# A change to a kernel

A Trainium2 kernel in raw Bass. Each change is traced through the code before it is run; then its result is given, and at the end why.

## The inputs

The reference program's inputs, by name, type and shape:

~~~text
x: float32 [500, 256]
src: int32 [16500]
dst: int32 [16500]
edge_attr_128: float32 [16500, 128]
edge_attr_64: float32 [16500, 64]
edge_weight: float32 [16500]
L0_gnn_w1: float32 [256, 64]
L0_gnn_b1: float32 [64]
L0_gnn_kw1: float32 [128, 32]
L0_gnn_kb1: float32 [32]
L0_gnn_kw2: float32 [32, 4160]
L0_gnn_kb2: float32 [4160]
L0_gnn_w2: float32 [64, 256]
L0_gnn_b2: float32 [256]
L0_gnn_g_in: float32 [256]
L0_gnn_be_in: float32 [256]
L0_gnn_m_in: float32 [256]
L0_gnn_v_in: float32 [256]
L0_gnn_g_msg: float32 [64]
L0_gnn_be_msg: float32 [64]
L0_gnn_m_msg: float32 [64]
L0_gnn_v_msg: float32 [64]
L0_gnn_g_upd: float32 [64]
L0_gnn_be_upd: float32 [64]
L0_gnn_m_upd: float32 [64]
L0_gnn_v_upd: float32 [64]
L0_gnn_g_out: float32 [256]
L0_gnn_be_out: float32 [256]
L0_gnn_m_out: float32 [256]
L0_gnn_v_out: float32 [256]
L1_gnn_Wq: float32 [256, 256]
L1_gnn_bq: float32 [256]
L1_gnn_Wk: float32 [256, 256]
L1_gnn_bk: float32 [256]
L1_gnn_Wv: float32 [256, 256]
L1_gnn_bv: float32 [256]
L1_gnn_We: float32 [64, 256]
L1_gnn_be: float32 [256]
L1_gnn_bias: float32 [256]
~~~

## The kernel

This version passes the check below. Parts that the changes do not touch are left out, as marked.

~~~python
import concourse.bass as bass
from concourse import mybir
from contextlib import ExitStack
N, E = 500, 16500
D, DE0, DE1 = 256, 128, 64
H0, KH = 64, 32
HEADS, C = 8, 32
EPS = 1e-5
P = 128
NB, NP = 4, 125
A = 2
STEPS = -(-E // (P * A * 2))
GR = 2 * STEPS
CH = GR * A
EP = CH * P
GE = A * P
WIN = 6
WIN1 = 16
R1 = 2 * WIN1
KI = KH + 1
SEGS = 3
SEG = STEPS // SEGS
IPS = KI // SEG
XW = KI * WIN
CS = CH * WIN
ROUNDS = -(-N // WIN)
SC = CS // SEGS
PC = 99
NPC = CS // PC
VECS0 = ["g_in", "be_in", "m_in", "v_in", "g_out", "be_out", "m_out", "v_out", "b2"]
VECS1 = ["bq", "bk", "bv", "be", "bias"]
assert N == NB * NP and SC <= 512 and CS % PC == 0 and SEG * SEGS == STEPS and IPS * SEG == KI and A * (XW + WIN) <= 512
F = mybir.dt.float32
FR = mybir.dt.float32r
I32 = mybir.dt.int32
ALU = mybir.AluOpType
ACT = mybir.ActivationFunctionType
AX = mybir.AxisListType.X
class Chain:
    def __init__(self, eng, sem):
        self.eng, self.sem, self.n = eng, sem, 0
# ... lines 42 to 47 left out
    def link(self, ins):
        self(ins)
        self.wait()
def ds(start, size):
    return bass.ds(start, size)
def normalised(nc, eng, ch, sqrt_in, sqrt_done, tiles, xin, hout, n, ready=None):
# ... lines 54 to 63 left out
    last = nc.vector.tensor_scalar(hout[:, :, :], hout[:, :, :], 0.0, None, ALU.max)
# ... lines 65 to 75 left out
def build(nc, a, out):
    mtab = nc.dram_tensor("mtab", [N, 2 * H0], F, kind="Internal").ap()
    qtab = nc.dram_tensor("qtab", [N, D], F, kind="Internal").ap()
    ktab = nc.dram_tensor("ktab", [N + WIN1, 2 * D], F, kind="Internal").ap()
    vtab = nc.dram_tensor("vtab", [N + WIN1, 2 * D], F, kind="Internal").ap()
    eh_d = nc.dram_tensor("eh_d", [P, GR, GE], F, kind="Internal").ap()
    src_d = nc.dram_tensor("src_d", [EP], F, kind="Internal").ap()
    dst_d = nc.dram_tensor("dst_d", [EP], F, kind="Internal").ap()
    lo_i_d = nc.dram_tensor("lo_i_d", [CH], I32, kind="Internal").ap()
    lo_d = nc.dram_tensor("lo_d", [CH], F, kind="Internal").ap()
    span_d = nc.dram_tensor("span_d", [CH], F, kind="Internal").ap()
    node_d = nc.dram_tensor("node_d", [CS], F, kind="Internal").ap()
    ctx = ExitStack()
    with ctx:
        def sb(name, shape, dt=F, c=ctx):
            return c.enter_context(nc.sbuf_tensor(name, shape, dt))
# ... lines 92 to 94 left out
        psum = ctx.enter_context(nc.psum_tensor("psum", [P, 8, 512], F))
        s.psum = psum
        s.ps = [psum[:, i, :] for i in range(8)]
        s.ident = sb("ident", [P, P])
        s.xres = sb("xres", [NP, NB, D])
        s.src_i = sb("src_i", [P, CH], I32)
# ... lines 101 to 116 left out
        s.kb1 = sb("kb1", [KH, 1])
        s.kw1 = sb("kw1", [P, KH])
# ... lines 119 to 130 left out
def stage_nodes0(nc, a, s, mtab, lo_d, lo_i_d, span_d, node_d, src_d, dst_d, ktab, vtab):
    with ExitStack() as ctx:
        def sb(name, shape, dt=F):
            return ctx.enter_context(nc.sbuf_tensor(name, shape, dt))
        def sem(name):
            return ctx.enter_context(nc.semaphore(name))
# ... lines 137 to 164 left out
        hi = sb("hi", [STEPS, C4])
# ... lines 166 to 200 left out
        def _(sp):
            sp.dma_start(s.h[:, :, :], a["x"].rearrange("(b p) d -> p b d", p=NP)).then_inc(x_in, 16)
            sp.dma_start(vec[:, :, :].rearrange("p a d -> p (a d)"), a["vecs0"].to_broadcast([NP, len(VECS0) * D])).then_inc(vec_in, 16)
            sp.dma_start(small[:, :, :].rearrange("p a d -> p (a d)"), a["msg_vecs"].to_broadcast([NP, 5 * H0])).then_inc(vec_in, 16)
            sp.dma_start(up[:, :], a["upd_vecs"]).then_inc(vec_in, 16)
            sp.dma_start(w1[:, :, :], a["w1"].rearrange("(k p) j -> p k j", p=P)).then_inc(weights_in, 16)
            sp.dma_start(s.w2s[:, :], a["w2"]).then_inc(weights_in, 16)
            sp.dma_start(s.w[:, :], a["w_pc"]).then_inc(edge_in, 16)
            sp.wait_ge(rows_ready, 1)
            sp.dma_start(dst_d.rearrange("(g a) -> g a", a=C4 * P), drf[:, :, :].rearrange("g a e -> g (a e)")).then_inc(rows_out, 16)
            sp.dma_start(src_d.rearrange("(g a) -> g a", a=C4 * P), srf[:, :, :].rearrange("g a e -> g (a e)")).then_inc(rows_out, 16)
            sp.dma_start(ktab[N:, :], zero[:, :]).then_inc(rows_out, 16)
            sp.dma_start(vtab[N:, :], zero[:, :]).then_inc(rows_out, 16)
            sp.wait_ge(rows_out, 64)
            sp.wait_ge(m_ready, 1)
            sp.dma_start(mtab.rearrange("(b p) d -> p b d", p=NP), Mt[:, :, :].bitcast(F)).then_inc(m_out, 16)
            sp.wait_ge(m_out, 16)
        @block.scalar
        def _(act):
            act.dma_start(dr[:, :, :], a["dst_rows"]).then_inc(dst_in, 16)
            act.dma_start(sr[:, :, :], a["src_rows"]).then_inc(dst_in, 16)
            act.dma_start(s.src_i[:, :], a["src_pc"]).then_inc(edge_in, 16)
            act.dma_start(dst_i[:, :], a["dst_pc"]).then_inc(edge_in, 16)
            act.dma_start(s.kw1[:, :], a["kw1"]).then_inc(edge_in, 16)
            act.dma_start(s.kb1[:, :], a["kb1"]).then_inc(edge_in, 16)
            act.dma_start(s.T[0:H0, :, :], a["T"]).then_inc(edge_in, 16)
            act.dma_start(s.T[H0:P, :, :], a["T"]).then_inc(edge_in, 16)
            act.dma_start(s.T0[:, :], a["T0"]).then_inc(edge_in, 16)
            act.wait_ge(win_ready, 1)
            act.dma_start(lo_d.rearrange("(g a) -> g a", a=C4), lo[:, :]).then_inc(win_out, 16)
            act.dma_start(lo_i_d.rearrange("(g a) -> g a", a=C4), lo_i[:, :]).then_inc(win_out, 16)
            act.dma_start(span_d.rearrange("(g a) -> g a", a=C4), span[:, :]).then_inc(win_out, 16)
            act.dma_start(node_d.rearrange("(g a) -> g a", a=C4 * WIN), nodes[:, :, :].rearrange("g a w -> g (a w)")).then_inc(win_out, 16)
            act.wait_ge(win_out, 64)
            act.dma_start(lob[:, :], lo_d.rearrange("(o c) -> o c", o=1).to_broadcast([P, CH])).then_inc(win_in, 16)
            act.dma_start(s.lo_i[:, :], lo_i_d.rearrange("(o c) -> o c", o=1)).then_inc(win_in, 16)
            act.dma_start(spans[:, :], span_d.rearrange("(o c) -> o c", o=1)).then_inc(win_in, 16)
            act.dma_start(s.node[:, :], node_d.rearrange("(q j) -> q j", j=NPC)).then_inc(win_in, 16)
            act.wait_ge(sqrt_in, 1)
            act.activation(vr[:, :], vv[:, :], ACT.Sqrt).then_inc(sqrt_done, 1)
            act.activation(upt[:, 0:1], upt[:, 1:2], ACT.Sqrt).then_inc(sqrt_done, 1)
            act.wait_ge(sqrt_in, 2)
            act.activation(s.rs[:, :], s.var[:, :], ACT.Sqrt).then_inc(sqrt_done, 1)
            act.wait_ge(hT_done, 2)
            for k in range(2):
                act.activation(s.hT[:, k, :, :].rearrange("p b n -> p (b n)"), s.ps[k][:, 0:N], ACT.Copy).then_inc(hT_ready, 1)
        @block.gpsimd
        def _(pl):
            ch = Chain(pl, pool)
            ch(nc.gpsimd.memset(s.ident[:, :], 0.0))
            ch(nc.gpsimd.iota(s.iota_n[:, :], pattern=[[1, N]], base=0, channel_multiplier=0, allow_small_or_imprecise_dtypes=True))
            ch(nc.gpsimd.iota(s.iota_w[:, :], pattern=[[1, WIN]], base=0, channel_multiplier=0, allow_small_or_imprecise_dtypes=True))
            ch(nc.gpsimd.iota(s.nodeid[:, :], pattern=[[NP, NB]], base=0, channel_multiplier=1, allow_small_or_imprecise_dtypes=True))
            ch(nc.gpsimd.iota(slot_i[:, :], pattern=[[0, 1]], base=0, channel_multiplier=1))
            ch(nc.gpsimd.memset(zero[:, :], 0.0))
            ch.wait()
            ch(nc.gpsimd.affine_select(out=s.ident[:, :], in_=s.ident[:, :], compare_op=ALU.not_equal, fill=1.0,
                                       base=0, pattern=[[-1, P]], channel_multiplier=1))
        @block.vector
        def _(ve):
# ... lines 261 to 271 left out
            nc.vector.tensor_tensor(nodes[:, :, :], lo[:, :].unsqueeze(2).to_broadcast([STEPS, C4, WIN]),
                                    s.iota_w[0:STEPS, :].unsqueeze(1).to_broadcast([STEPS, C4, WIN]), ALU.add).then_inc(win_ready, 1)
            nc.vector.tensor_copy(lox[:, :, :], lo[:, :].unsqueeze(2).to_broadcast([STEPS, C4, R1])).then_inc(lox_ready, 1)
            ch.link(nc.vector.tensor_scalar(slot_i[:, :], slot_i[:, :], R1 - 1, 1, ALU.bitwise_and, ALU.logical_shift_right))
# ... lines 276 to 331 left out
        def _(pe):
            pe.wait_ge(pool, 7)
            pe.wait_ge(lox_ready, 1)
            nc.tensor.transpose(s.ps[3][:, 0:STEPS], lox[:, :, :].rearrange("g a r -> g (a r)"), s.ident[0:STEPS, 0:STEPS]).then_inc(wn_done, 1)
            pe.wait_ge(h_ready, 1)
            for k in range(2):
                for b in range(NB):
                    last = nc.tensor.transpose(s.ps[k][:, b * NP:(b + 1) * NP], s.h[:, b, k * P:(k + 1) * P], s.ident[0:NP, 0:NP])
                last.then_inc(hT_done, 1)
            pe.wait_ge(weights_in, 32)
            pe.wait_ge(hT_ready, 2)
            for b in range(NB):
                for k in range(2):
                    last = nc.tensor.matmul(s.ps[2][0:NP, b * H0:(b + 1) * H0], s.hT[:, k, b, :], w1[:, k, :],
                                            start=(k == 0), stop=(k == 1))
            last.then_inc(mm_done, 1)
def stage_edges0(nc, a, s, mtab, eh_d):
    with ExitStack() as ctx:
        def sb(name, shape, dt=F):
            return ctx.enter_context(nc.sbuf_tensor(name, shape, dt))
        def sem(name):
            return ctx.enter_context(nc.semaphore(name))
        def two(f, name, *args):
            return [f(f"{name}{u}", *args) for u in range(2)]
        ea = two(sb, "ea", [P, 2, GE])
        hi = two(sb, "ehi", [P, GE])
        eh = two(sb, "eh", [P, GE], FR)
        idx = two(sb, "idx", [P, A], I32)
        mg = two(sb, "mg", [P, A, 2 * H0], FR)
        hidT = two(sb, "hidT", [KH, GE])
        wh = two(sb, "wh", [P, A, KI])
        wp = two(sb, "wp", [P, 2, A, KI])
        mask = two(sb, "mask", [P, A, WIN])
        X = two(sb, "X", [P, A, 2, KI, WIN], FR)
        Ts = sb("Ts", [P, IPS, H0])
        BT = sb("BT", [P, KI, CS])
        CT = sb("CT", [KI, CS])
        UT = sb("UT", [H0, CS])
        U = sb("U", [PC, NPC, H0])
        sel = sb("sel", [PC, NPC, N])
        ea_in = two(sem, "ea_in")
        eh_out = two(sem, "eh_out")
        mg_in = [[sem(f"mg_in{u}{c}") for c in range(A)] for u in range(2)]
        idx_ready = sem("idx_ready")
        hidT_done = sem("hidT_done")
        hidT_kept = sem("hidT_kept")
# ... lines 378 to 383 left out
        bt_done = sem("bt_done")
        bt_kept = sem("bt_kept")
# ... lines 386 to 388 left out
        ut_kept = sem("ut_kept")
# ... lines 390 to 393 left out
        round_done = sem("round_done")
        waited = sem("waited0")
        waited_act = sem("waited0_act")
        block = ctx.enter_context(nc.Block())
        FREE = 2
        YW = XW + WIN
        def rounds(eng):
            return eng.value_load(s.rounds[0:1, 0:1], min_val=0, max_val=ROUNDS - 1) + 1
        @block.sync
        def _(sp):
            with sp.Fori(0, rounds(sp)) as r:
                with sp.Fori(0, STEPS) as t:
                    for u in range(2):
                        g = t * 2 + u
                        sp.wait_ge(hidT_done, r * GR + g + 1)
                        sp.wait_ge(eh_ready, r * GR + g + 1)
                        sp.dma_start(ea[u][:, :, :].rearrange("p a e -> p (a e)"), a["ea"][:, ds(g * (2 * GE), 2 * GE)]).then_inc(ea_in[u], 16)
        @block.gpsimd
        def _(pl):
            with pl.Fori(0, rounds(pl)) as r:
                with pl.Fori(0, STEPS) as t:
                    for u in range(2):
                        g = t * 2 + u
                        pl.wait_ge(bt_done, (r * GR + g) * A + A)
                        pl.wait_ge(idx_ready, r * GR + g + 1)
                        pl.sem_inc(waited, 1)
                        for c in range(A):
                            pl.indirect_dma_start(mg[u][:, c, :].bitcast(F), None, mtab, bass.IndirectOffsetOnAxis(idx[u][:, c:c + 1], 0))\
                              .then_inc(mg_in[u][c], 16)
        @block.tensor
        def _(pe):
            pe.sem_inc(hidT_done, FREE)
            pe.sem_inc(hid_done, FREE)
            pe.sem_inc(bt_done, FREE * A)
            pe.sem_inc(ts_used, 1)
            def hidden(r, t, u):
                g = t * 2 + u
                pe.wait_ge(ea_in[u], (r * STEPS + t) * 16 + 16)
                pe.wait_ge(hidT_kept, r * GR + g + 1)
                nc.tensor.matmul(s.ps[2 + u][0:KH, 0:GE], s.kw1[:, :], ea[u][:, 0, :], start=True, stop=True).then_inc(hidT_done, 1)
            def turned(r, t, u):
                g = t * 2 + u
                pe.wait_ge(hidT_kept, r * GR + g + (FREE + 1))
                pe.wait_ge(wh_ready, r * GR + g + 1)
                pe.sem_inc(waited, 1)
                for c in range(A):
                    last = nc.tensor.transpose(s.ps[4 + u][:, c * KH:(c + 1) * KH], hidT[u][:, c * P:(c + 1) * P], s.ident[0:KH, 0:KH])
                last.then_inc(hid_done, 1)
            def sums(r, t, u):
                g = t * 2 + u
                pe.wait_ge(bt_kept, r * GR + g + 1)
                for c in range(A):
                    pe.wait_ge(mg_in[u][c], (r * STEPS + t) * 16 + 16)
                    pe.wait_ge(x_ready, (r * GR + g) * A + c + 1)
                    for part in range(2):
                        nc.tensor.matmul(s.ps[u][:, c * YW:c * YW + XW], mg[u][:, c, :], X[u][:, c, part, :, :].rearrange("p i w -> p (i w)"),
                                         start=(part == 0), stop=(part == 1))
                    nc.tensor.matmul(s.ps[u][0:KI, c * YW + XW:(c + 1) * YW], wh[u][:, c, :], mask[u][:, c, :],
                                     start=True, stop=True).then_inc(bt_done, 1)
            def edges_T(r, n, i, seg, first, last_i):
                for j in range(IPS):
                    last = nc.tensor.matmul(s.ps[6][0:H0, 0:SC], Ts[:, j, :], BT[:, ds(i * IPS + j, 1), ds(seg * SC, SC)].rearrange("p i c -> p (i c)"),
                                            start=(first and j == 0), stop=False)
                last.then_inc(ts_used, 1)
            def step(r, t):
                turned(r, t, 1)
                hidden(r, t + 1, 0)
                sums(r, t, 0)
                turned(r, t + 1, 0)
                hidden(r, t + 1, 1)
                sums(r, t, 1)
            def apply_T(r, seg, i, start=False):
                pe.wait_ge(ts_ready, (r * SEGS + seg) * SEG + i + 1)
                edges_T(r, None, i, seg, start, None)
            def apply_T0(r, seg):
                nc.tensor.matmul(s.ps[6][0:H0, 0:SC], s.T0[:, :], CT[:, ds(seg * SC, SC)], start=False, stop=True).then_inc(ut_done, 1)
            with pe.Fori(0, rounds(pe)) as r:
                hidden(r, 0, 0)
                turned(r, 0, 0)
                hidden(r, 0, 1)
                with pe.Fori(0, SEG) as t:
                    step(r, t)
                with pe.Fori(0, SEGS - 2) as v:
                    pe.wait_ge(bt_kept, r * GR + (v + 1) * (2 * SEG) + FREE)
                    pe.wait_ge(ut_kept, r * SEGS + v + 1)
                    apply_T(r, v, 0, True)
                    step(r, (v + 1) * SEG)
                    with pe.Fori(1, SEG) as i:
                        apply_T(r, v, i)
                        step(r, (v + 1) * SEG + i)
                    apply_T0(r, v)
                v = SEGS - 2
                pe.wait_ge(bt_kept, r * GR + (v + 1) * (2 * SEG) + FREE)
                pe.wait_ge(ut_kept, r * SEGS + v + 1)
                apply_T(r, v, 0, True)
                step(r, (v + 1) * SEG)
                with pe.Fori(1, SEG - 1) as i:
                    apply_T(r, v, i)
                    step(r, (v + 1) * SEG + i)
                apply_T(r, v, SEG - 1)
                turned(r, STEPS - 1, 1)
                sums(r, STEPS - 1, 0)
                sums(r, STEPS - 1, 1)
                apply_T0(r, v)
                v = SEGS - 1
                pe.wait_ge(bt_kept, r * GR + GR + FREE)
                pe.wait_ge(ut_kept, r * SEGS + v + 1)
                apply_T(r, v, 0, True)
                with pe.Fori(1, SEG) as i:
                    apply_T(r, v, i)
                apply_T0(r, v)
                pe.wait_ge(ut_kept, r * SEGS + (SEGS + 1))
                pe.sem_inc(waited, 1)
                for j in range(NPC):
                    last = nc.tensor.transpose(s.ps[7][0:PC, j * H0:(j + 1) * H0], UT[:, j:CS:NPC], s.ident[0:H0, 0:H0])
# ... lines 509 to 516 left out
        def _(act):
            act.sem_inc(hidT_kept, FREE)
            act.sem_inc(bt_kept, FREE)
            act.sem_inc(ut_kept, 1)
            def prepare(r, t, u):
                g = t * 2 + u
                act.wait_ge(bt_done, (r * GR + g) * A + A)
                nc.scalar.copy(idx[u][:, :], s.src_i[:, ds(g * A, A)]).then_inc(idx_ready, 1)
                act.wait_ge(hidT_done, r * GR + g + (FREE + 1))
                act.wait_ge(hid_done, r * GR + g + 1)
                nc.scalar.activation(hidT[u][:, :], s.ps[2 + u][0:KH, 0:GE], ACT.Relu, bias=s.kb1[:, :]).then_inc(hidT_kept, 1)
                act.wait_ge(eh_out[u], (r * STEPS + t) * 16)
                act.wait_ge(eh_ready, r * GR + g + 1)
                nc.scalar.activation(eh[u][0:DE1, :], ea[u][0:DE1, 1, :], ACT.Copy)
                nc.scalar.activation(hi[u][DE1:P, :].bitcast(FR), ea[u][DE1:P, 1, :], ACT.Copy).then_inc(hi_ready, 1)
            def keep(r, t, u):
                g = t * 2 + u
                act.wait_ge(bt_done, (r * GR + g) * A + (FREE * A + A))
                at = g * (A * WIN)
                for c in range(A):
                    nc.scalar.activation(BT[:, :, ds(at + c * WIN, WIN)], s.ps[u][:, c * YW:c * YW + XW].rearrange("p (i w) -> p i w", w=WIN), ACT.Copy)
                nc.scalar.activation(CT[:, ds(at, A * WIN)].rearrange("p (c w) -> p c w", c=A),
                                     s.ps[u][0:KI, 0:A * YW].rearrange("p (c y) -> p c y", c=A)[:, :, XW:YW], ACT.Copy).then_inc(bt_kept, 1)
                act.wait_ge(eh_ready, r * GR + g + (FREE + 1))
                act.dma_start(eh_d[:, ds(g, 1), :].rearrange("p g e -> p (g e)"), eh[u][:, :].bitcast(F)).then_inc(eh_out[u], 16)
            def load_T(r, v, i):
                act.wait_ge(ts_used, (r * SEGS + v) * SEG + i + 1)
                nc.scalar.copy(Ts[:, :, :], s.T[:, ds(i * IPS, IPS), :]).then_inc(ts_ready, 1)
            def keep_UT(r, v):
                act.wait_ge(ut_done, r * SEGS + v + 1)
                nc.scalar.activation(UT[:, ds(v * SC, SC)], s.ps[6][0:H0, 0:SC], ACT.Copy).then_inc(ut_kept, 1)
            def step(r, t):
                keep(r, t, 0)
                prepare(r, t + 1, 0)
                keep(r, t, 1)
                prepare(r, t + 1, 1)
            with act.Fori(0, rounds(act)) as r:
                prepare(r, 0, 0)
                prepare(r, 0, 1)
                with act.Fori(0, SEG) as t:
                    step(r, t)
                with act.Fori(0, SEGS - 2) as v:
                    with act.Fori(0, SEG) as i:
                        load_T(r, v, i)
                        step(r, (v + 1) * SEG + i)
                    keep_UT(r, v)
                with act.Fori(0, SEG - 1) as i:
                    load_T(r, SEGS - 2, i)
                    step(r, (SEGS - 1) * SEG + i)
                load_T(r, SEGS - 2, SEG - 1)
                keep(r, STEPS - 1, 0)
                keep(r, STEPS - 1, 1)
                keep_UT(r, SEGS - 2)
                with act.Fori(0, SEG) as i:
                    load_T(r, SEGS - 1, i)
                keep_UT(r, SEGS - 1)
                act.wait_ge(u_done, r + 1)
                nc.scalar.activation(U[:, :, :].rearrange("p a j -> p (a j)"), s.ps[7][0:PC, 0:NPC * H0], ACT.Copy).then_inc(u_kept, 1)
                for u in range(2):
                    act.wait_ge(eh_out[u], (r + 1) * (16 * STEPS))
                act.wait_ge(round_done, r + 1)
                act.sem_inc(waited_act, 1)
        @block.vector
        def _(ve):
            ve.sem_inc(eh_ready, FREE)
            ve.sem_inc(wh_ready, FREE)
            with ve.Fori(0, rounds(ve)) as r:
                with ve.Fori(0, STEPS) as t:
                    for u in range(2):
                        g = t * 2 + u
                        n = r * GR + g
                        ve.wait_ge(bt_done, n * A + A)
                        nc.vector.tensor_tensor(mask[u][:, :, :], s.dl[:, ds(g * A, A)].unsqueeze(2).to_broadcast([P, A, WIN]),
                                                s.iota_w[:, :].unsqueeze(1).to_broadcast([P, A, WIN]), ALU.is_equal)
                        nc.vector.tensor_copy(wh[u][:, :, KH], s.w[:, ds(g * A, A)])
                        ve.wait_ge(hid_done, n + (FREE + 1))
                        nc.vector.tensor_tensor(wh[u][:, :, 0:KH], s.ps[4 + u][:, 0:A * KH].rearrange("p (a i) -> p a i", a=A),
                                                s.w[:, ds(g * A, A)].unsqueeze(2).to_broadcast([P, A, KH]), ALU.mult).then_inc(wh_ready, 1)
                        ve.wait_ge(wh_ready, n + (FREE + 1))
                        nc.vector.tensor_copy(wp[u][:, 0, :, :].bitcast(FR), wh[u][:, :, :]).then_inc(wp_ready, 1)
                        ve.wait_ge(hi_ready, n + 1)
                        nc.vector.tensor_tensor(eh[u][DE1:P, :], ea[u][DE1:P, 1, :], hi[u][DE1:P, :], ALU.subtract).then_inc(eh_ready, 1)
                        ve.wait_ge(wp_ready, n * 2 + 1)
                        nc.vector.tensor_tensor(wp[u][:, 1, :, :].bitcast(FR), wh[u][:, :, :], wp[u][:, 0, :, :], ALU.subtract).then_inc(wp_ready, 1)
                        ve.wait_ge(wp_ready, n * 2 + 2)
                        for c in range(A):
# ... lines 603 to 614 left out
def stage_nodes1(nc, a, s, qtab, ktab, vtab):
    with ExitStack() as ctx:
        def sb(name, shape, dt=F):
            return ctx.enter_context(nc.sbuf_tensor(name, shape, dt))
        def sem(name):
            return ctx.enter_context(nc.semaphore(name))
# ... lines 621 to 628 left out
        W = sb("Wqkv", [P, 2, 3, D])
# ... lines 630 to 652 left out
        def _(sp):
            sp.dma_start(vec[:, :, :].rearrange("p a d -> p (a d)"), a["vecs1"].to_broadcast([NP, len(VECS1) * D])).then_inc(vec_in, 16)
            for i, n in enumerate(("Wq", "Wk", "Wv")):
                sp.dma_start(W[:, :, i, :], a[n].rearrange("(k p) j -> p k j", p=P)).then_inc(w_in, 16)
            sp.wait_ge(q_ready, 1)
            sp.dma_start(qtab.rearrange("(b p) d -> p b d", p=NP), qf[:, :, :]).then_inc(kv_out, 16)
            for i, tab in enumerate((ktab, vtab)):
                sp.wait_ge(kv_ready, i + 1)
                sp.dma_start(tab[0:N, :].rearrange("(b p) d -> p b d", p=NP), kv[:, i, :, :, :].rearrange("p b h d -> p b (h d)")).then_inc(kv_out, 16)
            sp.wait_ge(kv_out, 48)
        @block.scalar
        def _(act):
            act.activation(updR[:, :], s.updT[:, :], ACT.Relu, bias=s.upd_ab[:, 1:2], scale=s.upd_ab[:, 0:1]).then_inc(upd_ready, 1)
            act.wait_ge(sqrt_in, 1)
            act.activation(s.rs[:, :], s.var[:, :], ACT.Sqrt).then_inc(sqrt_done, 1)
            act.wait_ge(hT_done, 2)
            for k in range(2):
                act.activation(s.hT[:, k, :, :].rearrange("p b n -> p (b n)"), s.ps[2 + k][:, 0:N], ACT.Copy).then_inc(hT_ready, 1)
            for i in range(2):
                act.wait_ge(sum_ready, i + 1)
                act.activation(kv[:, i, :, 0, :].bitcast(FR), kvf[:, i, :, :], ACT.Copy).then_inc(hi_ready, 1)
        @block.tensor
        def _(pe):
            pe.wait_ge(upd_ready, 1)
            for b in range(NB):
                last = nc.tensor.matmul(s.ps[b // 2][0:NP, (b % 2) * D:(b % 2 + 1) * D], updR[:, b * NP:(b + 1) * NP], s.w2s[:, :],
                                        start=True, stop=True)
            last.then_inc(out0_done, 1)
            pe.wait_ge(h_ready, 1)
            for k in range(2):
                for b in range(NB):
                    last = nc.tensor.transpose(s.ps[2 + k][:, b * NP:(b + 1) * NP], s.h[:, b, k * P:(k + 1) * P], s.ident[0:NP, 0:NP])
                last.then_inc(hT_done, 1)
            pe.wait_ge(hT_ready, 2)
            pe.wait_ge(w_in, 48)
            for i in range(3):
                for b in range(NB):
                    bank = s.ps[(4, 6, 0)[i] + b // 2]
                    for k in range(2):
                        last = nc.tensor.matmul(bank[0:NP, (b % 2) * D:(b % 2 + 1) * D], s.hT[:, k, b, :], W[:, k, i, :],
                                                start=(k == 0), stop=(k == 1))
                last.then_inc(qkv_done, 1)
        @block.vector
        def _(ve):
            ch = Chain(ve, dve)
            nv = {n: vec[:, i, :] for i, n in enumerate(VECS1)}
            ve.wait_ge(vec_in, 16)
            ch.link(nc.vector.tensor_tensor(kb[:, :], nv["bk"], nv["be"], ALU.add))
            ve.wait_ge(out0_done, 1)
            for b in range(2):
                ch(nc.vector.tensor_tensor(s.xres[:, 2 * b:2 * b + 2, :], s.ps[b][0:NP, :].rearrange("p (b d) -> p b d", b=2),
                                           s.xres[:, 2 * b:2 * b + 2, :], ALU.add))
            ch.wait()
            normalised(nc, ve, ch, sqrt_in, sqrt_done, (s.mean, s.var, s.rs, s.tmp4, s.sq), s.xres, s.h, 1, h_ready)
            ch.link(nc.vector.tensor_tensor(s.xres[:, :, :], s.xres[:, :, :], nv["bias"].unsqueeze(1).to_broadcast([NP, NB, D]), ALU.add))
            for i, (bias, to, ready) in enumerate(((nv["bq"], qf[:, :, :], q_ready), (kb[:, :], kvf[:, 0, :, :], sum_ready),
                                                   (nv["bv"], kvf[:, 1, :, :], sum_ready))):
                ve.wait_ge(qkv_done, i + 1)
                last = nc.vector.tensor_tensor(to.rearrange("p (a b) d -> p a b d", a=2), s.psum[0:NP, (4, 6, 0)[i]:(6, 8, 2)[i], :].rearrange("p a (b d) -> p a b d", b=2),
                                               bias.unsqueeze(1).unsqueeze(1).to_broadcast([NP, 2, 2, D]), ALU.add).then_inc(ready, 1)
                if i == 0:
                    ve.wait_ge(q_ready, 1)
                    ch.link(nc.vector.tensor_copy(s.QT[:, :, 0, :], qf[:, :, :]))
                    ch(nc.vector.tensor_tensor(s.QT[:, :, 1, :], qf[:, :, :], s.QT[:, :, 0, :].bitcast(F), ALU.subtract))
            for i in range(2):
                ve.wait_ge(hi_ready, i + 1)
                nc.vector.tensor_tensor(kv[:, i, :, 1, :].bitcast(FR), kvf[:, i, :, :], kv[:, i, :, 0, :], ALU.subtract).then_inc(kv_ready, 1)
def stage_scores(nc, a, s, qtab, ktab, eh_d, src_d, dst_d):
    with ExitStack() as ctx:
        def sb(name, shape, dt=F):
            return ctx.enter_context(nc.sbuf_tensor(name, shape, dt))
        def sem(name):
            return ctx.enter_context(nc.semaphore(name))
        def two(f, name, *args):
            return [f(f"{name}{u}", *args) for u in range(2)]
        We = sb("We", [P, D])
        Wp = sb("Wp", [P, 2, D], FR)
        eh = two(sb, "eh1", [P, GE], FR)
# ... lines 731 to 734 left out
        idx = two(sb, "idx1", [P, A], I32)
# ... lines 736 to 743 left out
        idx_ready = sem("idx1_ready")
# ... lines 745 to 753 left out
        round_done = sem("round1_done")
        waited = sem("waited1")
        block = ctx.enter_context(nc.Block())
        FREE = 2
        PE_Q = (1, A - 1)
        def rounds(eng):
            return eng.value_load(s.rounds1[0:1, 0:1], min_val=0, max_val=N // WIN1) + 1
        @block.sync
        def _(sp):
            sp.dma_start(We[0:DE1, :], a["We"]).then_inc(we_in, 16)
            sp.dma_start(We[DE1:P, :], a["We"]).then_inc(we_in, 16)
            chunks = dst_d.rearrange("(t c e) -> c t e", c=2 * A, e=P)
            for c in range(2 * A):
                sp.dma_start(s.dstb[c * R1:(c + 1) * R1, :, :], chunks[c:c + 1, :, :].to_broadcast([R1, STEPS, P])).then_inc(rows_in, 16)
            sp.dma_start(srcb[:, :, :], src_d.rearrange("(t c e) -> c t e", c=2 * A, e=P)[2 * A - 1:2 * A, :, :].to_broadcast([NP, STEPS, P])).then_inc(rows_in, 16)
            with sp.Fori(0, rounds(sp)) as r:
                with sp.Fori(0, STEPS) as t:
                    for u in range(2):
                        g = t * 2 + u
                        sp.wait_ge(key_done, r * GR + g + 1)
                        sp.dma_start(eh[u][:, :].bitcast(F), eh_d[:, ds(g, 1), :].rearrange("p g e -> p (g e)")).then_inc(eh_in[u], 16)
                        for c in range(A):
                            first = sp.value_load(s.start[0:1, ds(g * A + c, 1)], min_val=0, max_val=N)
                            row = (u * A + c) * R1
                            sp.dma_start(kw[row:row + R1, :].bitcast(F), ktab.rearrange("n (h d) -> (n h) d", h=2)[ds(first * 2, R1), :]).then_inc(kw_in[u][c], 16)
                sp.wait_ge(round_done, r + 1)
        @block.gpsimd
        def _(pl):
            with pl.Fori(0, rounds(pl)) as r:
                with pl.Fori(0, STEPS) as t:
                    for u in range(2):
                        g = t * 2 + u
                        pl.wait_ge(pr_ready, r * GR + g + 1)
                        pl.wait_ge(idx_ready, r * GR + g + 1)
                        pl.sem_inc(waited, 1)
                        for c in range(A):
                            if (u, c) != PE_Q:
                                pl.indirect_dma_start(qg[u][:, c, :], None, qtab, bass.IndirectOffsetOnAxis(idx[u][:, c:c + 1], 0))\
                                  .then_inc(qg_in[u][c], 16)
        @block.scalar
        def _(act):
            def prepare(r, t, u):
                g = t * 2 + u
                act.wait_ge(pr_ready, r * GR + g + 1)
                nc.scalar.copy(idx[u][:, :], s.src_i[:, ds(g * A, A)]).then_inc(idx_ready, 1)
            with act.Fori(0, rounds(act)) as r:
                prepare(r, 0, 0)
                prepare(r, 0, 1)
                with act.Fori(0, STEPS - 1) as t:
                    prepare(r, t + 1, 0)
                    act.wait_ge(q_done, r * STEPS + t + 1)
                    nc.scalar.activation(qg[1][:, A - 1, :], s.ps[4][:, 0:D], ACT.Copy).then_inc(q_kept, 1)
                    prepare(r, t + 1, 1)
                act.wait_ge(q_done, r * STEPS + STEPS)
                act.wait_ge(pr_ready, r * GR + GR)
                nc.scalar.activation(qg[1][:, A - 1, :], s.ps[4][:, 0:D], ACT.Copy).then_inc(q_kept, 1)
        @block.tensor
        def _(pe):
            pe.sem_inc(key_done, FREE)
            pe.wait_ge(wp_ready, 1)
            def queries(r, t):
                pe.wait_ge(oh_ready, r * STEPS + t + 1)
                pe.wait_ge(q_kept, r * STEPS + t)
                for b in range(NB):
                    for part in range(2):
                        last = nc.tensor.matmul(s.ps[4][:, 0:D], ohT[:, b, :], s.QT[:, b, part, :],
                                                start=(b == 0 and part == 0), stop=(b == NB - 1 and part == 1))
                last.then_inc(q_done, 1)
            def keys(r, t, u):
                g = t * 2 + u
                pe.wait_ge(eh_in[u], (r * STEPS + t) * 16 + 16)
                pe.wait_ge(mt_ready, r * GR + g + 1)
                pe.wait_ge(pr_ready, r * GR + g + 1)
                for c in range(A):
                    for part in range(2):
                        nc.tensor.matmul(s.ps[u * A + c][:, 0:D], eh[u][:, c * P:(c + 1) * P], Wp[:, part, :], start=(part == 0), stop=False)
                for c in range(A):
                    row = (u * A + c) * R1
                    pe.wait_ge(kw_in[u][c], (r * STEPS + t) * 16 + 16)
                    last = nc.tensor.matmul(s.ps[u * A + c][:, 0:D], mt[row:row + R1, :], kw[row:row + R1, :], start=False, stop=True)
                last.then_inc(key_done, 1)
            with pe.Fori(0, rounds(pe)) as r:
                with pe.Fori(0, STEPS) as t:
                    keys(r, t, 0)
                    queries(r, t)
                    keys(r, t, 1)
# ... lines 840 to 890 left out
def stage_softmax(nc, a, s):
    with ExitStack() as ctx:
        def sb(name, shape, dt=F):
            return ctx.enter_context(nc.sbuf_tensor(name, shape, dt))
        def sem(name):
            return ctx.enter_context(nc.semaphore(name))
# ... lines 897 to 911 left out
        def _(pl):
            part = s.alpha[:, first:, :]
            nc.gpsimd.affine_select(out=part, in_=part, compare_op=ALU.is_ge, fill=-3.0e38, base=E - 1 - first * P,
                                    pattern=[[-P, CH - first], [0, HEADS]], channel_multiplier=-1).then_inc(masked, 1)
            pl.wait_ge(pm_ready, 1)
            nc.gpsimd.partition_all_reduce(am[:, :], pm[:, :], P, bass.bass_isa.ReduceOp.max).then_inc(am_ready, 1)
            pl.wait_ge(sm_ready, 1)
            nc.gpsimd.partition_all_reduce(pm[:, :], sm[:, :], P, bass.bass_isa.ReduceOp.add).then_inc(total_ready, 1)
        @block.vector
        def _(ve):
            nc.vector.tensor_copy(s.wn[:, :], s.wn0[:, :])
            nc.vector.tensor_copy(s.start[:, :], s.lo_i[:, :])
            ve.wait_ge(masked, 1)
            nc.vector.tensor_reduce(pm[:, :], by_head, AX, ALU.max).then_inc(pm_ready, 1)
            ve.wait_ge(am_ready, 1)
            nc.vector.tensor_tensor(s.alpha[:, :, :], s.alpha[:, :, :], am[:, :].unsqueeze(1).to_broadcast([P, CH, HEADS]),
                                    ALU.subtract).then_inc(shifted, 1)
            ve.wait_ge(exp_done, 1)
            nc.vector.tensor_reduce(sm[:, :], by_head, AX, ALU.add).then_inc(sm_ready, 1)
            ve.wait_ge(total_ready, 1)
            nc.vector.reciprocal(s.rsum[:, :], pm[:, :]).then_inc(rsum_ready, 1)
        @block.scalar
        def _(act):
            act.wait_ge(shifted, 1)
            act.activation(s.alpha[:, :, :], s.alpha[:, :, :], ACT.Exp, scale=float(C) ** -0.5).then_inc(exp_done, 1)
def stage_values(nc, a, s, vtab, out):
    with ExitStack() as ctx:
        def sb(name, shape, dt=F):
            return ctx.enter_context(nc.sbuf_tensor(name, shape, dt))
        def sem(name):
            return ctx.enter_context(nc.semaphore(name))
        def two(f, name, *args):
            return [f(f"{name}{u}", *args) for u in range(2)]
# ... lines 945 to 964 left out
        turned = sem("turned")
# ... lines 966 to 971 left out
        FREE = 2
        HALF = D // 2
        def rounds(eng):
            return eng.value_load(s.rounds1[0:1, 0:1], min_val=0, max_val=N // WIN1) + 1
        @block.sync
        def _(sp):
            with sp.Fori(0, rounds(sp)) as r:
                with sp.Fori(0, STEPS) as t:
                    for u in range(2):
                        g = t * 2 + u
                        sp.wait_ge(vg_done, r * GR + g + 1)
                        for c in range(A):
                            first = sp.value_load(s.start[0:1, ds(g * A + c, 1)], min_val=0, max_val=N)
                            row = (u * A + c) * R1
                            sp.dma_start(vw[row:row + R1, :].bitcast(F), vtab.rearrange("n (h d) -> (n h) d", h=2)[ds(first * 2, R1), :]).then_inc(vw_in[u][c], 16)
                sp.wait_ge(round_done, r + 1)
            sp.wait_ge(res_ready, 1)
            sp.dma_start(out.rearrange("(b p) d -> p b d", p=NP), res[:, :, :]).then_inc(res_out, 16)
            sp.wait_ge(res_out, 16)
        @block.gpsimd
        def _(pl):
            pl.sem_inc(pl_ready, FREE)
            with pl.Fori(0, rounds(pl)) as r:
                with pl.Fori(0, STEPS) as t:
                    for u in range(2):
                        g = t * 2 + u
                        pl.wait_ge(ph_ready, r * GR + g + (FREE + 1))
                        pl.wait_ge(sum_done, r * GR + g + 1)
                        nc.gpsimd.tensor_tensor(pl_[u][:, :, :], pv[u][:, :, :], ph[u][:, :, :].bitcast(F), ALU.subtract).then_inc(pl_ready, 1)
        @block.scalar
        def _(act):
            act.sem_inc(ph_ready, FREE)
            with act.Fori(0, rounds(act)) as r:
                with act.Fori(0, STEPS) as t:
                    for u in range(2):
                        g = t * 2 + u
                        act.wait_ge(pv_ready, r * GR + g + (FREE + 1))
                        act.wait_ge(sum_done, r * GR + g + 1)
                        act.wait_ge(pl_ready, r * GR + g + 1)
                        nc.scalar.activation(ph[u][:, :, :], pv[u][:, :, :], ACT.Copy).then_inc(ph_ready, 1)
            act.wait_ge(all_done, 1)
            for h in range(2):
                act.activation(outT[:, h, :], s.ps[4 + h][:, 0:N], ACT.Copy).then_inc(outT_kept, 1)
# ... lines 1015 to 1100 left out
def kernel(**inputs):
# ... lines 1102 to 1135 left out
    aps = {n: nc.dram_tensor(f"in_{n}", v.shape, mybir.dt.from_np(v.dtype), kind="ExternalInput").ap() for n, v in arrays.items()}
    out = nc.dram_tensor("out", [N, D], F, kind="ExternalOutput").ap()
# ... lines 1138 to 1141 left out
~~~

## The check

Each version is built for the chip and then run in the instruction-level simulator with its race detector on. The run must end, and the outputs must be finite and agree with the reference within bounds. A version can fail by a data race, a semaphore race, a deadlock, NaN or inf, wrong values, a read of memory that it has not written, or a refusal by the build. The simulator fills memory that was never written with NaN and refuses most reads of bytes that still belong to an earlier tile.

## Change 1, to the kernel above

~~~diff
--- before.py
+++ after.py
@@ -18,8 +18,10 @@
 WIN1 = 16
 R1 = 2 * WIN1
 KI = KH + 1
-SEGS = 3
-SEG = STEPS // SEGS
+BUF0 = 3
+STEPS0 = GR // BUF0
+SEGS = 2
+SEG = STEPS0 // SEGS
 IPS = KI // SEG
 XW = KI * WIN
 CS = CH * WIN
@@ -29,7 +31,7 @@
 NPC = CS // PC
 VECS0 = ["g_in", "be_in", "m_in", "v_in", "g_out", "be_out", "m_out", "v_out", "b2"]
 VECS1 = ["bq", "bk", "bv", "be", "bias"]
-assert N == NB * NP and SC <= 512 and CS % PC == 0 and SEG * SEGS == STEPS and IPS * SEG == KI and A * (XW + WIN) <= 512
+assert N == NB * NP and SC <= 512 and CS % PC == 0 and SEG * SEGS == STEPS0 and BUF0 * STEPS0 == GR and IPS * SEG == KI and A * (XW + WIN) <= 512
 F = mybir.dt.float32
 FR = mybir.dt.float32r
 I32 = mybir.dt.int32
@@ -351,27 +353,27 @@
             return ctx.enter_context(nc.sbuf_tensor(name, shape, dt))
         def sem(name):
             return ctx.enter_context(nc.semaphore(name))
-        def two(f, name, *args):
-            return [f(f"{name}{u}", *args) for u in range(2)]
-        ea = two(sb, "ea", [P, 2, GE])
-        hi = two(sb, "ehi", [P, GE])
-        eh = two(sb, "eh", [P, GE], FR)
-        idx = two(sb, "idx", [P, A], I32)
-        mg = two(sb, "mg", [P, A, 2 * H0], FR)
-        hidT = two(sb, "hidT", [KH, GE])
-        wh = two(sb, "wh", [P, A, KI])
-        wp = two(sb, "wp", [P, 2, A, KI])
-        mask = two(sb, "mask", [P, A, WIN])
-        X = two(sb, "X", [P, A, 2, KI, WIN], FR)
+        def each(f, name, *args):
+            return [f(f"{name}{u}", *args) for u in range(BUF0)]
+        ea = each(sb, "ea", [P, 2, GE])
+        hi = each(sb, "ehi", [P, GE])
+        eh = each(sb, "eh", [P, GE], FR)
+        idx = each(sb, "idx", [P, A], I32)
+        mg = each(sb, "mg", [P, A, 2 * H0], FR)
+        hidT = each(sb, "hidT", [KH, GE])
+        wh = each(sb, "wh", [P, A, KI])
+        wp = each(sb, "wp", [P, 2, A, KI])
+        mask = each(sb, "mask", [P, A, WIN])
+        X = each(sb, "X", [P, A, 2, KI, WIN], FR)
         Ts = sb("Ts", [P, IPS, H0])
         BT = sb("BT", [P, KI, CS])
         CT = sb("CT", [KI, CS])
         UT = sb("UT", [H0, CS])
         U = sb("U", [PC, NPC, H0])
         sel = sb("sel", [PC, NPC, N])
-        ea_in = two(sem, "ea_in")
-        eh_out = two(sem, "eh_out")
-        mg_in = [[sem(f"mg_in{u}{c}") for c in range(A)] for u in range(2)]
+        ea_in = each(sem, "ea_in")
+        eh_out = each(sem, "eh_out")
+        mg_in = [[sem(f"mg_in{u}{c}") for c in range(A)] for u in range(BUF0)]
         idx_ready = sem("idx_ready")
         hidT_done = sem("hidT_done")
         hidT_kept = sem("hidT_kept")
@@ -395,29 +397,29 @@
         waited = sem("waited0")
         waited_act = sem("waited0_act")
         block = ctx.enter_context(nc.Block())
-        FREE = 2
+        FREE = BUF0
         YW = XW + WIN
         def rounds(eng):
             return eng.value_load(s.rounds[0:1, 0:1], min_val=0, max_val=ROUNDS - 1) + 1
         @block.sync
         def _(sp):
             with sp.Fori(0, rounds(sp)) as r:
-                with sp.Fori(0, STEPS) as t:
-                    for u in range(2):
-                        g = t * 2 + u
+                with sp.Fori(0, STEPS0) as t:
+                    for u in range(BUF0):
+                        g = t * BUF0 + u
                         sp.wait_ge(hidT_done, r * GR + g + 1)
                         sp.wait_ge(eh_ready, r * GR + g + 1)
                         sp.dma_start(ea[u][:, :, :].rearrange("p a e -> p (a e)"), a["ea"][:, ds(g * (2 * GE), 2 * GE)]).then_inc(ea_in[u], 16)
         @block.gpsimd
         def _(pl):
             with pl.Fori(0, rounds(pl)) as r:
-                with pl.Fori(0, STEPS) as t:
-                    for u in range(2):
-                        g = t * 2 + u
-                        pl.wait_ge(bt_done, (r * GR + g) * A + A)
+                with pl.Fori(0, STEPS0) as t:
+                    for u in range(BUF0):
+                        g = t * BUF0 + u
                         pl.wait_ge(idx_ready, r * GR + g + 1)
-                        pl.sem_inc(waited, 1)
                         for c in range(A):
+                            pl.wait_ge(bt_done, (r * GR + g) * A + c + 1)
+                            pl.sem_inc(waited, 1)
                             pl.indirect_dma_start(mg[u][:, c, :].bitcast(F), None, mtab, bass.IndirectOffsetOnAxis(idx[u][:, c:c + 1], 0))\
                               .then_inc(mg_in[u][c], 16)
         @block.tensor
@@ -427,23 +429,23 @@
             pe.sem_inc(bt_done, FREE * A)
             pe.sem_inc(ts_used, 1)
             def hidden(r, t, u):
-                g = t * 2 + u
-                pe.wait_ge(ea_in[u], (r * STEPS + t) * 16 + 16)
+                g = t * BUF0 + u
+                pe.wait_ge(ea_in[u], (r * STEPS0 + t) * 16 + 16)
                 pe.wait_ge(hidT_kept, r * GR + g + 1)
-                nc.tensor.matmul(s.ps[2 + u][0:KH, 0:GE], s.kw1[:, :], ea[u][:, 0, :], start=True, stop=True).then_inc(hidT_done, 1)
+                nc.tensor.matmul(s.ps[3 + u][0:KH, 0:GE], s.kw1[:, :], ea[u][:, 0, :], start=True, stop=True).then_inc(hidT_done, 1)
             def turned(r, t, u):
-                g = t * 2 + u
+                g = t * BUF0 + u
                 pe.wait_ge(hidT_kept, r * GR + g + (FREE + 1))
                 pe.wait_ge(wh_ready, r * GR + g + 1)
                 pe.sem_inc(waited, 1)
                 for c in range(A):
-                    last = nc.tensor.transpose(s.ps[4 + u][:, c * KH:(c + 1) * KH], hidT[u][:, c * P:(c + 1) * P], s.ident[0:KH, 0:KH])
+                    last = nc.tensor.transpose(s.ps[3 + u][:, GE + c * KH:GE + (c + 1) * KH], hidT[u][:, c * P:(c + 1) * P], s.ident[0:KH, 0:KH])
                 last.then_inc(hid_done, 1)
             def sums(r, t, u):
-                g = t * 2 + u
+                g = t * BUF0 + u
                 pe.wait_ge(bt_kept, r * GR + g + 1)
                 for c in range(A):
-                    pe.wait_ge(mg_in[u][c], (r * STEPS + t) * 16 + 16)
+                    pe.wait_ge(mg_in[u][c], (r * STEPS0 + t) * 16 + 16)
                     pe.wait_ge(x_ready, (r * GR + g) * A + c + 1)
                     for part in range(2):
                         nc.tensor.matmul(s.ps[u][:, c * YW:c * YW + XW], mg[u][:, c, :], X[u][:, c, part, :, :].rearrange("p i w -> p (i w)"),
@@ -456,12 +458,10 @@
                                             start=(first and j == 0), stop=False)
                 last.then_inc(ts_used, 1)
             def step(r, t):
-                turned(r, t, 1)
-                hidden(r, t + 1, 0)
-                sums(r, t, 0)
-                turned(r, t + 1, 0)
-                hidden(r, t + 1, 1)
-                sums(r, t, 1)
+                for u in range(BUF0):
+                    turned(r, t + (u + 1) // BUF0, (u + 1) % BUF0)
+                    hidden(r, t + (u + 2) // BUF0, (u + 2) % BUF0)
+                    sums(r, t, u)
             def apply_T(r, seg, i, start=False):
                 pe.wait_ge(ts_ready, (r * SEGS + seg) * SEG + i + 1)
                 edges_T(r, None, i, seg, start, None)
@@ -473,35 +473,27 @@
                 hidden(r, 0, 1)
                 with pe.Fori(0, SEG) as t:
                     step(r, t)
-                with pe.Fori(0, SEGS - 2) as v:
-                    pe.wait_ge(bt_kept, r * GR + (v + 1) * (2 * SEG) + FREE)
-                    pe.wait_ge(ut_kept, r * SEGS + v + 1)
-                    apply_T(r, v, 0, True)
-                    step(r, (v + 1) * SEG)
-                    with pe.Fori(1, SEG) as i:
-                        apply_T(r, v, i)
-                        step(r, (v + 1) * SEG + i)
-                    apply_T0(r, v)
-                v = SEGS - 2
-                pe.wait_ge(bt_kept, r * GR + (v + 1) * (2 * SEG) + FREE)
-                pe.wait_ge(ut_kept, r * SEGS + v + 1)
-                apply_T(r, v, 0, True)
-                step(r, (v + 1) * SEG)
+                pe.wait_ge(bt_kept, r * GR + SEG * BUF0 + FREE)
+                pe.wait_ge(ut_kept, r * SEGS + 1)
+                apply_T(r, 0, 0, True)
+                step(r, SEG)
                 with pe.Fori(1, SEG - 1) as i:
-                    apply_T(r, v, i)
-                    step(r, (v + 1) * SEG + i)
-                apply_T(r, v, SEG - 1)
-                turned(r, STEPS - 1, 1)
-                sums(r, STEPS - 1, 0)
-                sums(r, STEPS - 1, 1)
-                apply_T0(r, v)
-                v = SEGS - 1
+                    apply_T(r, 0, i)
+                    step(r, SEG + i)
+                apply_T(r, 0, SEG - 1)
+                turned(r, STEPS0 - 1, 1)
+                hidden(r, STEPS0 - 1, 2)
+                sums(r, STEPS0 - 1, 0)
+                turned(r, STEPS0 - 1, 2)
+                sums(r, STEPS0 - 1, 1)
+                sums(r, STEPS0 - 1, 2)
+                apply_T0(r, 0)
                 pe.wait_ge(bt_kept, r * GR + GR + FREE)
-                pe.wait_ge(ut_kept, r * SEGS + v + 1)
-                apply_T(r, v, 0, True)
+                pe.wait_ge(ut_kept, r * SEGS + 2)
+                apply_T(r, 1, 0, True)
                 with pe.Fori(1, SEG) as i:
-                    apply_T(r, v, i)
-                apply_T0(r, v)
+                    apply_T(r, 1, i)
+                apply_T0(r, 1)
                 pe.wait_ge(ut_kept, r * SEGS + (SEGS + 1))
                 pe.sem_inc(waited, 1)
                 for j in range(NPC):
@@ -518,19 +510,21 @@
             act.sem_inc(hidT_kept, FREE)
             act.sem_inc(bt_kept, FREE)
             act.sem_inc(ut_kept, 1)
+            def indices(r, t, u):
+                for c in range(A):
+                    act.wait_ge(mg_in[u][c], (r * STEPS0 + t) * 16)
+                nc.scalar.copy(idx[u][:, :], s.src_i[:, ds((t * BUF0 + u) * A, A)]).then_inc(idx_ready, 1)
             def prepare(r, t, u):
-                g = t * 2 + u
-                act.wait_ge(bt_done, (r * GR + g) * A + A)
-                nc.scalar.copy(idx[u][:, :], s.src_i[:, ds(g * A, A)]).then_inc(idx_ready, 1)
+                g = t * BUF0 + u
                 act.wait_ge(hidT_done, r * GR + g + (FREE + 1))
                 act.wait_ge(hid_done, r * GR + g + 1)
-                nc.scalar.activation(hidT[u][:, :], s.ps[2 + u][0:KH, 0:GE], ACT.Relu, bias=s.kb1[:, :]).then_inc(hidT_kept, 1)
-                act.wait_ge(eh_out[u], (r * STEPS + t) * 16)
+                nc.scalar.activation(hidT[u][:, :], s.ps[3 + u][0:KH, 0:GE], ACT.Relu, bias=s.kb1[:, :]).then_inc(hidT_kept, 1)
+                act.wait_ge(eh_out[u], (r * STEPS0 + t) * 16)
                 act.wait_ge(eh_ready, r * GR + g + 1)
                 nc.scalar.activation(eh[u][0:DE1, :], ea[u][0:DE1, 1, :], ACT.Copy)
                 nc.scalar.activation(hi[u][DE1:P, :].bitcast(FR), ea[u][DE1:P, 1, :], ACT.Copy).then_inc(hi_ready, 1)
             def keep(r, t, u):
-                g = t * 2 + u
+                g = t * BUF0 + u
                 act.wait_ge(bt_done, (r * GR + g) * A + (FREE * A + A))
                 at = g * (A * WIN)
                 for c in range(A):
@@ -546,34 +540,31 @@
                 act.wait_ge(ut_done, r * SEGS + v + 1)
                 nc.scalar.activation(UT[:, ds(v * SC, SC)], s.ps[6][0:H0, 0:SC], ACT.Copy).then_inc(ut_kept, 1)
             def step(r, t):
-                keep(r, t, 0)
-                prepare(r, t + 1, 0)
-                keep(r, t, 1)
-                prepare(r, t + 1, 1)
+                for u in range(BUF0):
+                    indices(r, t + 1, u)
+                    keep(r, t, u)
+                    prepare(r, t + 1, u)
             with act.Fori(0, rounds(act)) as r:
-                prepare(r, 0, 0)
-                prepare(r, 0, 1)
+                for u in range(BUF0):
+                    indices(r, 0, u)
+                for u in range(BUF0):
+                    prepare(r, 0, u)
                 with act.Fori(0, SEG) as t:
                     step(r, t)
-                with act.Fori(0, SEGS - 2) as v:
-                    with act.Fori(0, SEG) as i:
-                        load_T(r, v, i)
-                        step(r, (v + 1) * SEG + i)
-                    keep_UT(r, v)
                 with act.Fori(0, SEG - 1) as i:
-                    load_T(r, SEGS - 2, i)
-                    step(r, (SEGS - 1) * SEG + i)
-                load_T(r, SEGS - 2, SEG - 1)
-                keep(r, STEPS - 1, 0)
-                keep(r, STEPS - 1, 1)
-                keep_UT(r, SEGS - 2)
+                    load_T(r, 0, i)
+                    step(r, SEG + i)
+                load_T(r, 0, SEG - 1)
+                for u in range(BUF0):
+                    keep(r, STEPS0 - 1, u)
+                keep_UT(r, 0)
                 with act.Fori(0, SEG) as i:
-                    load_T(r, SEGS - 1, i)
-                keep_UT(r, SEGS - 1)
+                    load_T(r, 1, i)
+                keep_UT(r, 1)
                 act.wait_ge(u_done, r + 1)
                 nc.scalar.activation(U[:, :, :].rearrange("p a j -> p (a j)"), s.ps[7][0:PC, 0:NPC * H0], ACT.Copy).then_inc(u_kept, 1)
-                for u in range(2):
-                    act.wait_ge(eh_out[u], (r + 1) * (16 * STEPS))
+                for u in range(BUF0):
+                    act.wait_ge(eh_out[u], (r + 1) * (16 * STEPS0))
                 act.wait_ge(round_done, r + 1)
                 act.sem_inc(waited_act, 1)
         @block.vector
@@ -581,16 +572,16 @@
             ve.sem_inc(eh_ready, FREE)
             ve.sem_inc(wh_ready, FREE)
             with ve.Fori(0, rounds(ve)) as r:
-                with ve.Fori(0, STEPS) as t:
-                    for u in range(2):
-                        g = t * 2 + u
+                with ve.Fori(0, STEPS0) as t:
+                    for u in range(BUF0):
+                        g = t * BUF0 + u
                         n = r * GR + g
                         ve.wait_ge(bt_done, n * A + A)
                         nc.vector.tensor_tensor(mask[u][:, :, :], s.dl[:, ds(g * A, A)].unsqueeze(2).to_broadcast([P, A, WIN]),
                                                 s.iota_w[:, :].unsqueeze(1).to_broadcast([P, A, WIN]), ALU.is_equal)
                         nc.vector.tensor_copy(wh[u][:, :, KH], s.w[:, ds(g * A, A)])
                         ve.wait_ge(hid_done, n + (FREE + 1))
-                        nc.vector.tensor_tensor(wh[u][:, :, 0:KH], s.ps[4 + u][:, 0:A * KH].rearrange("p (a i) -> p a i", a=A),
+                        nc.vector.tensor_tensor(wh[u][:, :, 0:KH], s.ps[3 + u][:, GE:GE + A * KH].rearrange("p (a i) -> p a i", a=A),
                                                 s.w[:, ds(g * A, A)].unsqueeze(2).to_broadcast([P, A, KH]), ALU.mult).then_inc(wh_ready, 1)
                         ve.wait_ge(wh_ready, n + (FREE + 1))
                         nc.vector.tensor_copy(wp[u][:, 0, :, :].bitcast(FR), wh[u][:, :, :]).then_inc(wp_ready, 1)
~~~

### Trace

1. The diff, hunk by hunk.
 - Constants: `BUF0 = 3`, `STEPS0 = GR // BUF0`, `SEGS = 2`, `SEG = STEPS0 // SEGS`; the assert is reworded.
 - Buffers: `two` becomes `each`, so `ea`, `hi`, `eh`, `idx`, `mg`, `hidT`, `wh`, `wp`, `mask`, `X` and the semaphores `ea_in`, `eh_out`, `mg_in` get three copies.
 - `FREE = BUF0`; the sync and gpsimd loops walk 22 trips of three; the gather waits on `bt_done` per chunk.
 - PE: `hidden` goes to bank 3+u columns 0:256, `turned` to the same bank from column 256, `sums` to banks 0 to 2; `step` is a loop; the segment code is unrolled for two segments.
 - ACT: `indices` is split out of `prepare`; `step` and the segment code are rewritten.
 - DVE: three buffers, and the read moves to bank 3+u from column GE.

2. Constants. STEPS = ceil(16500/512) = 33, GR = 66, CH = 132, KI = 33, CS = 792. Now STEPS0 = 22, SEG = 11, IPS = 3, SC = 396. The assert holds: 396 <= 512, 11*2 = 22, 3*22 = 66, 3*11 = 33, 2*204 = 408. One segment is 11*3 = 33 groups of 12 columns, which is 396 = SC. Closed.

3. Space. Per partition one buffer set is 2048+1024+1024+8+1024+1024+264+528+48+3168 = 10160 bytes, so growth is about 10 KiB. The shared allocations are mostly left out, including which context they sit in, so no total can be formed.

4. Shared banks 3 to 5. Can PE write `hidden(n+3)` in quadrant 0 while DVE still reads `turned(n)` from the same bank? The Trainium skill's PSUM page makes bank by quadrant the unit of collision, so disjoint columns do not help. In `step`, `hidden` of group n+3 is issued after `sums(n)`, and `sums(n)` waits `x_ready` for group n. DVE produces X from `wh`, after its read of that bank. `turned(n)` itself waits `hidT_kept >= n + 4`, so the ACT read of `hidden(n)` is over. The columns are disjoint and each product in that bank is complete in a single instruction, so clearing the written bits costs nothing. No collision here. The rest of the X production is left out; its preceding waits are printed.

5. `idx` and `mg`. Can ACT overwrite `idx[u]` while a gather reads it? `indices` waits `mg_in[u][c] >= (r*STEPS0+t)*16` for both chunks, which is completion of every earlier gather in that slot. The gather waits `bt_done >= n*2 + c + 1`; with 6 preset, this means chunk c of group n-3 is done, so `mg[u][c]` has been read. The next gather needs `idx_ready`, which follows the copy, so `mg_in` cannot run ahead. Ordered.

6. `ea`, `hidT`, `eh`, `hi` with three slots. `hid_done >= n+1` with 3 preset means the transposes of n-3 finished; `eh_out[u]` counts trips of its slot; `eh_ready >= n+1` means DVE finished n-3. The `ea` load waits `hidT_done` and `eh_ready` for n-3, and `eh_ready` follows `hi_ready`, so the ACT reads are covered too.

7. Lookahead, run by hand. PE begins with `hidden` 0, `turned` 0, `hidden` 1. Step 0 then gives: turned 1, hidden 2, sums 0; turned 2, hidden 3, sums 1; turned 3, hidden 4, sums 2. So while PE sums group n it has issued hidden through n+2. ACT begins with indices 0, 1, 2 and prepare 0, 1, 2, then step 0: keep 0, prepare 3; keep 1, prepare 4; keep 2, prepare 5. ACT therefore prepares n+3 after keeping n. Does prepare 5 get its input? `act.wait_ge(hidT_done, r * GR + g + (FREE + 1))` for g = 5 is 9, which is 3 preset plus hidden 0 to 5. Hidden 5 belongs to PE step 1, u = 0, issued before sums 3. PE reaches it with no new need: turned 4 wants prepare 4, already done. Inside the first loop this flows.

8. The boundary between the loops, round 0. Last trip t = 10 on PE: turned 31, hidden 32, sums 30; turned 32, hidden 33, sums 31; turned 33, hidden 34, sums 32. Then PE runs
 `pe.wait_ge(bt_kept, r * GR + SEG * BUF0 + FREE)`, value 36,
 `pe.wait_ge(ut_kept, r * SEGS + 1)`, value 1, met by the preset,
 `apply_T(r, 0, 0, True)`, which waits `ts_ready >= 1`,
 and only then `step(r, SEG)`, whose u = 0 part issues hidden 35.
 ACT last trip t = 10: keep 30, prepare 33; keep 31, prepare 34; keep 32, prepare 35. Keep 32 raises `bt_kept` to 36, so PE passes the first wait.

9. Can ACT leave that trip? Prepare 35 waits `hidT_done >= 35 + 4 = 39`. PE has delivered 3 preset plus hidden 0 to 34, which is 38. The 39th is hidden 35, behind `apply_T(r, 0, 0, True)` on PE. The `ts_ready` it needs comes from `nc.scalar.copy(Ts...).then_inc(ts_ready, 1)` in `load_T(r, 0, 0)`, which ACT issues after the loop `with act.Fori(0, SEG) as t: step(r, t)`, hence after prepare 35. PE waits for ACT's `load_T`; ACT waits for PE's hidden 35. A cycle.

10. Is there another way out? The printed `hidT_done` increments are the preset and `hidden`; the printed `ts_ready` increment is in `load_T`. Waits block the rest of their own queue, and PE's `turned(34)` also stands behind `apply_T`. With two buffers the ends matched: sums n was preceded by hidden n+2 and ACT prepared n+2, so the last prepare of a trip was fed before the trip ended. Three buffers moved ACT to n+3 and left PE at n+2. DVE and gpsimd cannot help, since neither issues `hidden` or `load_T`.

11. Remaining places. At the tail, PE's `turned(21,1)`, `hidden(21,2)`, sums 63, turned 65, sums 64, sums 65 cover all 66 groups; `keep` runs through 65 too. The same cycle would recur before every `apply_T(r, 0, i)`. `eh_out` ends at 16*22 per slot, matching the final wait.

12. Weighing. Slot reuse and shared banks close. The cycle of steps 8 and 9 uses fixed counts, 38 against 39, and is met on every schedule in round 0 at the end of the first segment. An overflow of SBUF at build cannot be settled and stays a small possibility. The forecast is a hang with ACT at `hidT_done` and PE at `ts_ready`.

Verdict before the run: it deadlocks (chance of passing: 3 in 100).

### Result

The version deadlocked.

~~~text
DeadlockException: Deadlock detected!
simulate(): machine quiescent with 19 timeline(s) still parked — deadlock:
  Core 0: PE waits for ACT, ACT waits for PE.
  The program has branches, so an instruction said to be still to come may never run.
  Core 0: PE is stuck at I-654 (Matmult, kernel.py:457): ts_ready (Sem145) is 0 and must be >= 1. ACT I-1368 (TensorCopy, kernel.py:538) would add 1, but comes 11 instructions after I-1345, where ACT is stuck; 2 more instructions would add to it.
  Core 0: ACT is stuck at I-1345 (RegisterAlu, just before kernel.py:521): hidT_done (Sem135) is 38 and must be >= 39. PE I-496 (Matmult, kernel.py:435) adds 1 on each pass of its loop, and PE is stuck in that loop at I-654; 11 more instructions would add to it.
  Core 0: DVE is stuck at I-1740 (TensorTensor, kernel.py:584): hid_done (Sem137) is 37 and must be >= 38. PE I-503 (Matmult, kernel.py:442) adds 1 on each pass of its loop, and PE is stuck in that loop at I-654; 11 more instructions would a
~~~

## Trying a fix

Steps 8 and 9 found it: PE's `ts_ready` is 0 and must be 1, while ACT's `hidT_done` is 38 and must be 39. DVE's `hid_done`, 37 against 38, follows from it. PE must issue hidden n+3 before the trip ends, but after sums n, which guards the shared bank.

~~~diff
--- before.py
+++ after.py
@@ -461,6 +461,6 @@
                 for u in range(BUF0):
                     turned(r, t + (u + 1) // BUF0, (u + 1) % BUF0)
-                    hidden(r, t + (u + 2) // BUF0, (u + 2) % BUF0)
                     sums(r, t, u)
+                    hidden(r, t + 1, u)
             def apply_T(r, seg, i, start=False):
                 pe.wait_ge(ts_ready, (r * SEGS + seg) * SEG + i + 1)
@@ -472,4 +472,5 @@
                 turned(r, 0, 0)
                 hidden(r, 0, 1)
+                hidden(r, 0, 2)
                 with pe.Fori(0, SEG) as t:
                     step(r, t)
@@ -483,5 +484,4 @@
                 apply_T(r, 0, SEG - 1)
                 turned(r, STEPS0 - 1, 1)
-                hidden(r, STEPS0 - 1, 2)
                 sums(r, STEPS0 - 1, 0)
                 turned(r, STEPS0 - 1, 2)
~~~

At the boundary PE has issued hidden 0 to 35, so `hidT_done` reaches 39 and ACT gets to `load_T`. Each later trip matches likewise, and the tail needs no `hidden`, since step 20 issues 65. The `x_ready` waits of sums n still precede hidden n+3, so DVE has left the bank. No allocation grows. The remaining risk is a fault that the deadlock hid, likely in the left-out X code or in the round's end. Chance of passing: 85 in 100.

The patched version passed the check.

The pass confirms that the cycle is gone with ACT's lookahead kept; the patched version was not run on a chip. The patch cures the fault. It also changes one order in PE's queue: `turned` of n+2 now stands behind `hidden` of n+3 and its `ea_in` wait. "PE must issue hidden n+3" is false as a need: an ACT that prepared n+2 would do too. That DVE has left the bank was argued from left-out `x_ready` increments; the printed `ea_in` wait of `hidden` n+3 shows it too, since that load waits for `eh_ready` of group n. No hunk was tested alone.

## Why change 1 failed

The rule is that every count one engine waits for before a loop boundary has to come from instructions that the other issues before it waits, directly or through further waits, for something the first engine issues only past that boundary. It comes from the order of each queue. The two-buffer kernel kept it, since both engines reached n+2. The waits are plain semaphore counts, so a chip would hang too; the Trainium skill's page on hangs lists unsatisfiable semaphore waits as a cause.

The trace in hindsight. Steps 8 and 9 decided it, and both hold.

The recurrence in step 11 holds by recount: before each later `apply_T(r, 0, i)` of that segment the failing PE would again be one `hidden` short of ACT's last prepare, up to hidden 65 against 64 issued. The patched version feeds them all, because each trip of `step` now issues `hidden` as far as that prepare.

The space doubt of steps 3 and 12 is settled, since the version was built and simulated. Step 4 rested partly on left-out lines for the `x_ready` increments. The deadlock run did not settle it; the patched version keeps the bank layout and `hidden` of n+3 after `sums(n)`, and it passed with the race detector on.

To carry over. When a change deepens the buffering of a pipeline across engines, count each engine's lookahead at every loop boundary: the last trip's waits on one engine must be fed by instructions that the other issues before it waits for that engine's next stage.
